# A change to a kernel

A Trainium2 kernel in raw Bass. Each change is traced through the code before it is run; then its result is given, and at the end why.

## The inputs

From the reference program:

~~~python
kernel_name = 'mk_audio_tower_d1_tok_audfeat512_r4_3da636'
_drawn_inputs = setup_inputs
def setup_inputs(seed: int=0):
    np.random.seed(seed)
    _w = jnp.asarray
    def _rec_inputs():
        import jax
        import jax.numpy as jnp
        _rk = jax.random.key(seed)
        x = -0.000392918 + 0.999932 * jax.random.normal(jax.random.fold_in(_rk, 1), (64, 125, 128), jnp.float32)
        return x
    x = _rec_inputs()
    def _L0_tok_setup():
        import jax, jax.numpy as jnp
        import numpy as np
        from jax import lax
        B, T, D = (32, 256, 128)
        UNITS, WINDOW = (128, 3)
        key = jax.random.key(seed)
        k1, k2 = jax.random.split(key)
        x = jax.random.normal(k1, (B, T, D), dtype=jnp.float32)
        kernel = jax.random.normal(k2, (WINDOW, D, UNITS * 3), dtype=jnp.float32) * 0.05
        return {'x': x, 'kernel': kernel}
    _L0_tok_all = _L0_tok_setup()
    _L0_tok_in = {k: v for k, v in _L0_tok_all.items() if k in ('kernel',)}
    del _L0_tok_all
    def _L0_attn_setup():
        import jax, jax.numpy as jnp
        import numpy as np
        BATCH, SEQ, CH, ORDER = (4, 2048, 128, 64)
        def _rtf_kernel(A, B, L):
            C = A.shape[0]
            a = jnp.concatenate([jnp.ones((C, 1), A.dtype), A], axis=-1)
            a_f = jnp.fft.rfft(a, n=L, axis=-1)
            b_f = jnp.fft.rfft(B, n=L, axis=-1)
            return jnp.fft.irfft(b_f / a_f, n=L, axis=-1)
        key = jax.random.key(seed)
        k1, k2, k3 = jax.random.split(key, 3)
        x = jax.random.normal(k1, (BATCH, SEQ, CH), dtype=jnp.float32)
        A = 0.01 * jax.random.normal(k2, (CH, ORDER), dtype=jnp.float32)
        B = 0.01 * jax.random.normal(k3, (CH, ORDER), dtype=jnp.float32)
        h0 = jnp.zeros((1,), dtype=jnp.float32)
        return {'x': x, 'A': A, 'B': B, 'h0': h0}
    _L0_attn_all = _L0_attn_setup()
    _L0_attn_in = {k: v for k, v in _L0_attn_all.items() if k in ('A', 'B', 'h0')}
    del _L0_attn_all
    def _L0_ffn_setup():
        import jax, jax.numpy as jnp
        import numpy as np
        TOP_K = 2
        key = jax.random.key(seed)
        k1, k2, k3, k4 = jax.random.split(key, 4)
        B, S, D, F, E = (4, 128, 128, 512, 16)
        hidden_states = jax.random.normal(k1, (B, S, D), dtype=jnp.float32)
        gate_weight = jax.random.normal(k2, (E, D), dtype=jnp.float32) * 0.02
        w1 = jax.random.normal(k3, (E, F, D), dtype=jnp.float32) * 0.02
        w2 = jax.random.normal(k4, (E, D, F), dtype=jnp.float32) * 0.02
        return {'hidden_states': hidden_states, 'gate_weight': gate_weight, 'w1': w1, 'w2': w2}
    _L0_ffn_all = _L0_ffn_setup()
    _L0_ffn_in = {k: v for k, v in _L0_ffn_all.items() if k in ('gate_weight', 'w1', 'w2')}
    del _L0_ffn_all
    return {'x': x, 'L0_tok_kernel': _L0_tok_in['kernel'], 'L0_attn_A': _L0_attn_in['A'], 'L0_attn_B': _L0_attn_in['B'], 'L0_attn_h0': _L0_attn_in['h0'], 'L0_ffn_gate_weight': _L0_ffn_in['gate_weight'], 'L0_ffn_w1': _L0_ffn_in['w1'], 'L0_ffn_w2': _L0_ffn_in['w2']}
def setup_inputs(seed=0):
    import zlib
    import numpy as np
    out = dict(_drawn_inputs(seed))
    spreads = {}
    factors = {'L0_attn_A': 5.213}
    for name, (base, spread) in spreads.items():
        noise = np.random.default_rng([zlib.crc32(name.encode()), seed]).standard_normal(out[name].shape)
        drawn = base * np.exp(spread * noise) if base else spread * noise
        out[name] = jnp.asarray(drawn.astype(out[name].dtype))
    for name, factor in factors.items():
        out[name] = (out[name] * factor).astype(out[name].dtype)
    return out
~~~

## The kernel

This version passes the check below. Parts that the changes do not touch are left out, as marked.

~~~python
from contextlib import ExitStack
import numpy as np
import concourse.bass as bass
from concourse import mybir
FP32 = mybir.dt.float32
FP32R = mybir.dt.float32r
BF16 = mybir.dt.bfloat16
I32 = mybir.dt.int32
ALU = mybir.AluOpType
ACT = mybir.ActivationFunctionType
AX = mybir.AxisListType
B, TIN, D = 64, 125, 128
WIN = 3
T = TIN - WIN + 1
ORDER = 64
NF = T // 2 + 1
E, FF = 16, 512
EPS = 1e-5
CB = 4
NCH = B // CB
CW = CB * T
XW = CB * TIN
NV = XW - WIN + 1
XBUF = 4
CG = 8
NCG = D // CG
HP = 8
NHP = D // HP
HRES = 12
HLAG = 4
KROW = 256
WARM = 112
HB = 8
NHB = B // HB
QB = 16
NQ = B // QB
QW = QB * E
NORM_POOL = 8
NCHUNK = 2 * NQ
SLOT = 128
NTOK = B * T
NT = (2 * NTOK + E * (SLOT - 1)) // SLOT
UNROLL = 12
GG = 3
GSLOTS = 4
GBUF = GG * GSLOTS
# ... lines 47 to 53 stand in the diff
OG = 4
ON_ACT = 16
PER_Q = ON_ACT // OG
BITS = 8
assert NT % GG == 0 and UNROLL % GBUF == 0 and NT <= 256 and NA <= UNROLLED
def groups():
    last = NT - GG
    return [(n, GG) for n in range(0, last, GG)] + [(n, 1) for n in range(last, NT)]
GROUPS = groups()
EARLY_GROUPS = UNROLLED // GG
SPLIT = 112
EXPO = 32
BIAS = 2.0 ** 23
BIAS_HI = 0x4B000000 >> 7
TROW = 128
NEG = -3.0e38
ARENA = 10128
def match_table():
    s = np.arange(128)
    rows = [(2.0 * (s >> i & 1) - 1) / 2 ** i for i in range(7)]
    rows.append(sum(1.0 - (s >> i & 1) for i in range(7)) / 2 ** 24)
    t = np.zeros((128, OG, 128))
    for r in range(128):
        t[r, r // BITS % OG] = rows[r % BITS]
    return t.reshape(128, OG * 128)
def tables():
    n = np.arange(ORDER, dtype=np.float64)[:, None]
    k = np.arange(NF, dtype=np.float64)[None, :]
    w = 2 * np.pi * k / T
    m = np.arange(T, dtype=np.float64)[None, :]
    half = np.where(np.arange(NF) == 0, 1.0, 2.0)[:, None] / T
    ph = 2 * np.pi * k.T * (T - 1 - m) / T
    out = {
        "dft": np.concatenate([np.cos(w * n), -np.sin(w * n), np.cos(w * (n + 1)), -np.sin(w * (n + 1))], 1),
        "idft": np.concatenate([half * np.cos(ph), -half * np.sin(ph)], 1),
        "route": np.concatenate([
            np.tile(E - np.arange(E)[None, :], (128, 1)),
            (np.arange(128)[:, None] % E == np.arange(E)[None, :]) * 1.0,
            1 + np.arange(128)[:, None] / 128.0,
            2.0 ** (8 * np.arange(NCHUNK)[None, :] + np.arange(128)[:, None] // E - EXPO),
            np.arange(128)[:, None]], 1),
        "match": match_table(),
    }
    return {k: v.astype(np.float32) for k, v in out.items()}
def build(nc, x, wconv, fa, fb, h0, gate, w1, w2, dft, idft, route, match, out, kpad, table):
# ... lines 99 to 105 left out
    with ctx:
# ... lines 107 to 240 left out
        P = [pb(f"P{n}") for n in range(8)]
        PG, PX, PH, PR, PW = P[0:3], P[3], (P[4], P[5]), P[5:7], P[7]
        PK = (P[4], P[7], P[7], P[7])
        PT = P[4]
        PRT = P[5]
        XP = (P[0], P[1], P[2], P[3], P[6], P[7])
        total_at, base_at, count_at, eid_at = P[2][:, 400:401], P[2][:, 402:403], P[2][:, 384:384 + E], P[2][0:1, 408:408 + NB]
        W1_AT, MATCH_AT = {}, {}
        at_ring = 2 * NHB
        for part, q in ((range(0, 4), 0), (range(4, 7), 1), (range(7, E), 2), ((), 3)):
            for m in part:
                W1_AT[m], at_ring = at_ring, at_ring + 1
# ... lines 253 to 312 left out
        xn2_pool = sem("xn2_pool")
        logits_mm = sem("logits_mm")
        route_step = sem("route_step")
        mask_ready = sem("mask_ready")
        diff_ready = sem("diff_ready")
        wgt_ready = sem("wgt_ready")
        onehot = sem("onehot")
        bits_ready = sem("bits_ready")
        ring_read = sem("ring_read")
        ring_mm = sem("ring_mm")
        bits_mm = sem("bits_mm")
        bitsT_ready = sem("bitsT_ready")
        match_ok = sem("match_ok")
        esum_zero = sem("esum_zero")
        code_mm = sem("code_mm")
        idx_ready = sem("idx_ready")
        ends_ready = sem("ends_ready")
        eid_mm = sem("eid_mm")
        eid_ready = sem("eid_ready")
        gathered = [sem(f"gathered{n}") for n in range(EARLY_GROUPS)]
        g_transposed = sem("g_transposed")
        GT_ready = sem("GT_ready")
        expert_mm = sem("expert_mm")
        silu_done = sem("silu_done")
        esum_step = sem("esum_step")
        hsum_mm = sem("hsum_mm")
        y_step = sem("y_step")
        R_ready = sem("R_ready")
        RT_mm = sem("RT_mm")
        RT_high = sem("RT_high")
        mix_mm = sem("mix_mm")
        mixed = sem("mixed")
        RT_low = sem("RT_low")
        sum_high = sem("sum_high")
        sum_low = sem("sum_low")
        y_transposed = sem("y_transposed")
        yh_ready = sem("yh_ready")
        yl_ready = sem("yl_ready")
        xr = x.rearrange("(n b) t d -> n t b d", b=CB)
        w1r = w1.rearrange("e (q p) d -> p e q d", p=128)
        FILT_LAST = 12
        W1_FIRST = 12
# ... lines 355 to 361 stand in the diff
            return bass.AP(kpad.tensor, q * HP * KROW, [[1, 128], [KROW, HP], [1, T]])
        block = ctx.enter_context(nc.Block())
        @block.sync
        def _(sp):
            def load_x(c):
                for lo, hi in ((0, SPLIT), (SPLIT, TIN)):
                    sp.dma_start(xin[lo:hi, c % XBUF], xr[c, lo:hi]).then_inc(x_in[c % XBUF], 16)
            wr = wconv.rearrange("w d n -> d w n")
            def load_wk(g):
                sp.dma_start(wk[:, :, g * D:(g + 1) * D], wr[:, :, g * D:(g + 1) * D]).then_inc(wk_in[g], 16)
            load_x(0)
            load_wk(0)
            load_wk(1)
            load_x(1)
            load_wk(2)
            sp.dma_start(ab[:, 0], fa).then_inc(ab_in, 16)
            sp.dma_start(ab[:, 1], fb).then_inc(ab_in, 16)
            sp.dma_start(dft_sb[:], dft).then_inc(ab_in, 16)
            sp.dma_start(idft_sb[:], idft).then_inc(ab_in, 16)
            sp.dma_start(h0c[:], bass.AP(h0.tensor, 0, [[0, 128], [1, 1]])).then_inc(ab_in, 16)
            sp.dma_start(gate_in[:], gate).then_inc(ab_in, 16)
            for n in range(2, XBUF):
                load_x(n)
            sp.dma_start(route_sb[:], route).then_inc(const_in, 16)
            sp.dma_start(match_in[:], match).then_inc(const_in, 16)
            sp.wait_ge(pool_const, 1)
            sp.dma_start(table[0:TROW, :], zero[:, 0:D]).then_inc(zero_out, 16)
            sp.dma_start(bass.AP(table.tensor, (TROW + T) * D, [[TROW * D, B], [1, (TROW - T) * D]]),
                         zero[0:B, 0:(TROW - T) * D]).then_inc(zero_out, 16)
            def load_piece(q):
                if q >= 2:
                    sp.wait_ge(hank_ready, q - 1)
                sp.dma_start(stage[:, q % 2], hankel(q)).then_inc(stage_in[q % 2], 16)
            for c in range(2, NCH):
                if c + 2 < NCH:
                    sp.wait_ge(x_transposed, c + 3 - XBUF)
                    load_x(c + 2)
                if c == HLAG:
                    sp.wait_ge(kpad_out, 16)
                if c >= HLAG:
                    load_piece(c - HLAG)
            for q in range(NCH - HLAG, NHP):
# ... lines 404 to 416 left out
            def clear(m, lo, hi):
                sp.wait_ge(ring_mm, W1_AT[m] + 1)
# ... lines 419 to 429 left out
            sp.wait_ge(g_transposed, EARLY_GROUPS)
# ... lines 431 to 438 left out
        def _(pool):
# ... lines 440 to 460 left out
            with pool.Fori(0, NCH // 2) as i:
                for k in range(2):
                    rstd(i * 2 + k, k)
            pool.wait_ge(ident_ok, 1)
            nc.gpsimd.tensor_scalar(cmat[:], ident[:], 1.0 / D, None, ALU.subtract).then_inc(pool_const, 1)
            same8 = same_in.unsqueeze(1).to_broadcast([128, 8, E])
            pool.wait_ge(const_in, 32)
            nc.gpsimd.tensor_scalar(matchb[:], match_in[:], 1.0, None, ALU.mult).then_inc(match_ok, 1)
            nc.gpsimd.tensor_scalar(identb[:], ident[:], BIAS, None, ALU.mult)
            nc.gpsimd.tensor_tensor(samef[:].rearrange("p (b e) -> p b e", b=8), same8,
                                    onef[:].rearrange("p (b e) -> p b e", b=8), ALU.mult)
            nc.gpsimd.tensor_tensor(befb[:].rearrange("p (b e) -> p b e", b=8), same8,
                                    trib[:].rearrange("p (b e) -> p b e", b=8), ALU.mult)
            pool.affine_select(out=befe[:].rearrange("p (b e) -> p b e", b=8),
                               in_=onef[:].rearrange("p (b e) -> p b e", b=8), compare_op=ALU.is_gt, fill=0.0,
                               base=0, pattern=[[0, 8], [1, E]], channel_multiplier=-1)
            pool.memset(biasb[:], BIAS)
            pool.memset(below[:], -6.0)
            nc.gpsimd.tensor_scalar(rankb[:], rank_in, 1.0, None, ALU.mult).then_inc(pool_const, 1)
            def norms(g):
                pool.wait_ge(ve2_ready, g + 1)
                qb = slice(g * QB, (g + 1) * QB)
                nc.gpsimd.tensor_tensor(rs2[0:T, qb], ve2[0:T, qb], mhalf[0:T], ALU.pow).then_inc(rstd2, 1)
                pool.wait_ge(rstd2, g + 1)
                for b in range((g + 1) * QB - NORM_POOL, (g + 1) * QB):
                    a = nc.gpsimd.tensor_scalar(XN[0:T, b], H[0:T, b], mm2[0:T, 0, b:b + 1],
                                                rs2[0:T, b:b + 1], ALU.subtract, ALU.mult)
                a.then_inc(xn2_pool, 1)
            norms(0)
            for i in range(7):
                pool.memset(powers[:, i:i + 1], 2 ** i)
            pool.memset(powers[:, 7:8], 2 ** 24).then_inc(pool_const, 1)
            norms(1)
            norms(2)
            norms(3)
            def gather(n, g):
                pool.indirect_dma_start(
                    out=row_of(n), out_offset=None, in_=table[0:(QA * QB + 1) * TROW, :] if n < NA else table[:, :],
                    in_offset=bass.IndirectOffsetOnAxis(ap=idx[:, n:n + 1], axis=0),
                ).then_inc(gathered[g if g < EARLY_GROUPS else (g - EARLY_GROUPS) % GSLOTS], 16)
            pool.wait_ge(idx_ready, 1)
# ... lines 502 to 509 stand in the diff
                    if n == NA:
                        pool.wait_ge(idx_ready, 2)
                    gather(n, g)
            pool.wait_ge(esum_step, NT)
            for i, e in enumerate(in_parts):
                pool.wait_ge(sum_high, i + 1)
                if i >= 2:
                    pool.wait_ge(hsum_mm, in_parts[i - 2] + 1)
                nc.gpsimd.tensor_tensor(suml[:, i % 2], esum[:, e * FF:(e + 1) * FF], sumh[:, i % 2].bitcast(FP32),
                                        ALU.subtract).then_inc(sum_low, 1)
        @block.tensor
        def _(pe):
            def x_transposes(c, k, nth):
                pe.wait_ge(x_in[k], 32 * (nth + 1))
                if not (isinstance(c, int) and c == 0):
                    pe.wait_ge(xl_ready, c)
                for q in range(CB):
                    mm = nc.tensor.transpose(PX[:, q * TIN:(q + 1) * TIN], xin[0:TIN, k, q], ident[0:TIN, 0:TIN])
                mm.then_inc(x_transposed, 1)
            def gate_products(g, k, wpart, xpart, place):
                for w in range(WIN):
                    mm = nc.tensor.matmul(PG[g][:, 0:NV], wpart[:, w, g * D:(g + 1) * D], xpart[:, k, w:w + NV],
                                          start=(place == 0 and w == 0), stop=(place == 2 and w == WIN - 1))
                return mm
            def gates(c, k):
                pe.wait_ge(xl_ready, c + 1)
                for g in range(3):
                    if g == 2 and isinstance(c, int) and c == NCH - 1:
                        h_transposes(c - 1, (c - 1) % 2, False)
                    pe.wait_ge(gate_act, 3 * c - 3 + g + 1)
                    for place, (wpart, xpart) in enumerate(((wh, xh), (wh, xl), (wl, xh))):
                        mm = gate_products(g, k, wpart, xpart, place)
                    mm.then_inc(gate_mm, 1)
            def keep_warm(bank, n):
                for _ in range(n):
                    nc.tensor.matmul(bank[:, 0:128], onef[:], onef[:], start=True, stop=True)
            def h_transposes(c, k, first):
                pe.wait_ge(h_ready, c + 1)
                if not first:
                    pe.wait_ge(H_ready, c - 1)
                for q in range(CB):
                    mm = nc.tensor.transpose(PH[k][0:T, q * D:(q + 1) * D], hT[:, k, q * T:(q + 1) * T], ident[:])
                mm.then_inc(h_transposed, 1)
            def w1_transposes(m):
                e = (m + E // 2) % E
                pe.wait_ge(w1_in[m // (E // 2)], 16)
                pe.wait_ge(ring_read, W1_AT[m] - 1)
                for q in range(4):
                    mm = nc.tensor.transpose(PR[W1_AT[m] % 2][:, q * 128:(q + 1) * 128], w1raw[:, e, q], ident[:])
                mm.then_inc(ring_mm, 1)
            def logits(n):
                pe.wait_ge(ring_read, n + 1)
                bank, at = P[n // 4], (n % 4) * 64
# ... lines 563 to 566 left out
            def x2_transposes(n):
                if n >= 2:
                    pe.wait_ge(ring_read, n - 1)
# ... lines 570 to 581 left out
            def ranks(q):
# ... lines 583 to 585 left out
                for h in range(2):
                    mm = nc.tensor.matmul(P[q][:, h:h + 1], mask[0:T, q, h * 128:(h + 1) * 128], oneb[0:T, 0:1],
# ... lines 588 to 605 left out
                base = P[q][:, 4:6]
# ... lines 607 to 609 left out
                nc.tensor.matmul(P[q][:, 5:6], samef[:], cntP[:, 2 * q:2 * q + 1], start=False, stop=False)
                nc.tensor.matmul(base, befb[:], cntP[:, 2 * q:2 * q + 2], start=False, stop=True).then_inc(base_mm, 1)
            def picks(q):
                pe.wait_ge(OHc_ready, q + 1)
                for n in range(2 * QB):
                    if n >= ON_ACT:
                        pe.wait_ge(onehot, q * ((2 * QB - ON_ACT) // OB) + (n - ON_ACT) // OB + 1)
                    else:
                        pe.wait_ge(ring_read, MATCH_AT[q, n // OG] + 1)
                    b, k = n // 2, n % 2
                    nc.tensor.matmul(P[q][:, QW + b * E:QW + (b + 1) * E], ohl[q % 2][0:T, n],
# ... lines 621 to 627 left out
            def matches(q):
                pe.wait_ge(bitsT_ready, q + 1)
                for a in range(PER_Q):
                    at = MATCH_AT[q, a]
                    pe.wait_ge(ring_read, at - 1)
# ... lines 633 to 635 left out
            def pick_transposes(q):
                pe.wait_ge(V_ready, q + 1)
                for h in range(2):
                    mm = nc.tensor.transpose(P[q][:, h * 128:(h + 1) * 128], Vs[:, h * 128:(h + 1) * 128], ident[:])
# ... lines 640 to 702 left out
                    c = g * CG + j
                    n = WARM if j < CG - 1 else B
                    mm = nc.tensor.matmul(PG[g % 3][0:T, j * B:j * B + n], hank[0:T, c // HP % HRES, c % HP],
                                          XF[0:T, c * B:c * B + n], start=True, stop=True)
                mm.then_inc(conv_mm, 1)
            pe.wait_ge(H_added, NCG)
            pe.wait_ge(gateT_ready, 1)
            pe.wait_ge(pool_const, 4)
            def totals(nth, chunks):
                for c in range(chunks):
                    mm = nc.tensor.matmul(total_at, samef[:], cntP[:, c:c + 1], start=(c == 0), stop=(c == chunks - 1))
                mm.then_inc(total_mm, 1)
            def tile_base(nth):
                pe.wait_ge(tiles_ready, nth)
                nc.tensor.matmul(base_at, befe[:], tilesb[:, nth - 1:nth], start=True, stop=True).then_inc(tile_base_mm, 1)
            def tile_experts(nth, n):
                pe.wait_ge(ends_ready, nth)
                nc.tensor.matmul(eid_at[:, 0:n], onef[0:E - 1, 0:1], ends[:, 0:n], start=True, stop=True).then_inc(eid_mm, 1)
            def codes(nth, bank, HBs, chunks, before):
                pe.wait_ge(eid_ready, nth)
                for c in range(chunks):
                    pe.wait_ge(VT_ready, c + 1)
                    for k, part in enumerate((VTa, VTb)):
                        pe.wait_ge(HB_ready, before + 2 * c + k + 1)
                        mm = nc.tensor.matmul(bank[:, 0:HBs.shape[-1]], part[:, c], HBs[:, k, c],
                                              start=(c == 0 and k == 0), stop=(c == chunks - 1 and k == 1))
                mm.then_inc(code_mm, 1)
            def g_transposes(g, landed, sources):
                pe.wait_ge(landed[0], landed[1])
                if not (isinstance(g, int) and g < 1):
                    pe.wait_ge(GT_ready, g)
                for j, src in enumerate(sources):
                    mm = nc.tensor.transpose(PT[:, j * SLOT:(j + 1) * SLOT], src, ident[:])
                mm.then_inc(g_transposed, 1)
            def transposes_of(g):
                if g >= len(GROUPS):
                    return
                first, count = GROUPS[g]
                slot = g if g < EARLY_GROUPS else (g - EARLY_GROUPS) % GSLOTS
                users = [i for i in range(g + 1) if i == slot or (i >= EARLY_GROUPS and (i - EARLY_GROUPS) % GSLOTS == slot)]
                g_transposes(g, (gathered[slot], 16 * sum(GROUPS[i][1] for i in users)),
                             [row_of(n) for n in range(first, first + count)])
# ... lines 745 to 758 stand in the diff
                if n % UNROLL == 0:
                    last = min(n + UNROLL, NT)
                    pe.load(regs[0:last - n], eid[0:1, n:last])
                g = next(i for i, (first, count) in enumerate(GROUPS) if first <= n < first + count)
                pe.wait_ge(GT_ready, g + 1)
                j = n - GROUPS[g][0]
                expert(n, expert_bank(n), GTs[:, g % 2, j * SLOT:(j + 1) * SLOT], n % UNROLL)
            for q in range(3):
                quarter_logits(q)
            ranks(0)
            quarter_logits(3)
            ranks(1)
            totals(1, 2 * QA)
            for m in range(0, 4):
                w1_transposes(m)
            pe.wait_ge(match_ok, 1)
            bit_transposes(0)
            matches(0)
            tile_base(1)
            for m in range(4, 7):
                w1_transposes(m)
            picks(0)
            pick_transposes(0)
            bit_transposes(1)
            matches(1)
            tile_experts(1, NA)
            picks(1)
            pick_transposes(1)
            for m in range(7, 10):
                w1_transposes(m)
            codes(1, P[4], HBA, 2 * QA, 0)
# ... lines 790 to 810 stand in the diff
            for c in range(NCHUNK):
# ... lines 812 to 830 stand in the diff
                if n in RT_AT:
                    pe.wait_ge(R_ready, 1)
                    h = RT_AT.index(n)
                    if h == 0:
                        pe.wait_ge(ring_read, MATCH_AT[NQ - 1, PER_Q - 1] + 1)
                    else:
                        pe.wait_ge(RT_low, h)
                    for k in range(4):
                        b = (4 * h + k) * HB
                        mm = nc.tensor.transpose(PRT[:, k * T:(k + 1) * T],
                                                 L[0:T, b:b + HB].rearrange("p b e -> p (b e)"), ident[0:T, 0:T])
                    mm.then_inc(RT_mm, 1)
            with pe.Fori(UNROLLED // UNROLL, NT // UNROLL) as i:
                pe.load(regs, eid[0:1, bass.ds(i * UNROLL, UNROLL)])
                for j in range(UNROLL // GG):
                    g = i * (UNROLL // GG) + j
                    slot = (j + 1) % GSLOTS
                    nth = i - UNROLLED // UNROLL + (j + 1) // GSLOTS
                    g_transposes(g + 1, (gathered[slot], 16 * GG * (nth + 2)), rows[slot * GG:(slot + 1) * GG])
                    pe.wait_ge(GT_ready, g + 1)
                    for k in range(GG):
                        expert(i * UNROLL + j * GG + k, XP[(j * GG + k) % len(XP)],
                               GTs[:, j % 2, k * SLOT:(k + 1) * SLOT], j * GG + k)
            for n in range(NT // UNROLL * UNROLL, NT):
                g = next(i for i, (first, count) in enumerate(GROUPS) if first <= n < first + count)
                if n == GROUPS[g][0]:
                    transposes_of(g + 1)
                expert_of(n)
            pe.wait_ge(esum_step, NT)
            for e in range(E):
                if e >= 4:
                    pe.wait_ge(y_step, e - 3)
                if e not in in_parts:
                    nc.tensor.matmul(P[e % 4][:, :], onef[:], esum[:, e * FF:(e + 1) * FF],
                                     start=True, stop=True).then_inc(hsum_mm, 1)
                else:
                    k = in_parts.index(e) % 2
                    pe.wait_ge(sum_low, in_parts.index(e) + 1)
                    nc.tensor.matmul(P[e % 4][:, :], oner[:], sumh[:, k], start=True, stop=False)
                    nc.tensor.matmul(P[e % 4][:, :], oner[:], suml[:, k], start=False, stop=True).then_inc(hsum_mm, 1)
            pe.wait_ge(y_step, E + 1)
            for n in range(2):
                mm = nc.tensor.transpose(P[4 + n][:, 0:128], yrep.rearrange("p b e -> p (b e)"), ident[:])
            mm.then_inc(y_transposed, 1)
            keep_warm(P[6], 5)
            pe.wait_ge(RT_low, 2)
            for n in range(2 * NHB):
# ... lines 878 to 882 left out
                for place, (rpart, ypart) in enumerate(((RTh, yh), (RTl, yh), (RTh, yl))):
                    if n < 2 and place == 2:
                        pe.wait_ge(yl_ready, n + 1)
                    mm = nc.tensor.matmul(P[n % 4][0:T, :], rpart[:, n // 8, n // 2 % 4],
# ... lines 887 to 890 left out
        def _(act):
            def gate_acts(c, k, first):
                for g, (dst, func) in enumerate(((zg, ACT.Tanh), (fg, ACT.Sigmoid), (og, ACT.Sigmoid))):
                    if g == 2 and isinstance(c, int) and c == NCH - 1:
# ... lines 895 to 905 left out
            def copy_H(c, k):
                act.wait_ge(h_transposed, c + 1)
                nc.scalar.copy(H[0:T, bass.ds(c * CB, CB)].rearrange("p b c -> p (b c)") if not isinstance(c, int)
                               else H[0:T, c * CB:(c + 1) * CB].rearrange("p b c -> p (b c)"),
                               PH[k][0:T, :]).then_inc(H_ready, 1)
            def copy_w1T(m):
                e = (m + E // 2) % E
                act.wait_ge(ring_mm, W1_AT[m] + 1)
# ... lines 914 to 916 left out
                nc.scalar.copy(w1T[:, e * FF:(e + 1) * FF], PR[W1_AT[m] % 2][:, :]).then_inc(ring_read, 1)
            def filters(q, k, nth):
                act.wait_ge(stage_in[k], 16 * (nth + 1))
                if isinstance(q, int):
# ... lines 921 to 975 left out
            def copy_x2T(n):
# ... lines 977 to 979 left out
                nc.scalar.copy(x2T[:, n % 2].rearrange("p b t -> p (b t)"), PR[n % 2][:, 0:4 * T]).then_inc(ring_read, 1)
            def code_OH(q):
                act.wait_ge(mask_ready, q + 1)
                if q == 0:
                    act.wait_ge(const_in, 32)
                if q >= 2:
                    act.wait_ge(pick_mm, 2 * QB * (q - 1))
                nc.scalar.mul(OHc[0:T, q % 2], OH[0:T, q].rearrange("p k b e -> p (k b e)"),
                              code_t[0:T]).then_inc(OHc_ready, 1)
            def copy_V(q):
# ... lines 990 to 992 left out
                nc.scalar.copy(Vs[:], P[q][:, QW:2 * QW]).then_inc(V_ready, 1)
# ... lines 994 to 998 left out
            def low_onehots(q):
                for a in range(PER_Q):
                    act.wait_ge(ring_mm, MATCH_AT[q, a] + 1)
                    if q >= 2:
                        act.wait_ge(pick_mm, 2 * QB * (q - 2) + (a + 1) * OG)
                    nc.scalar.activation(ohl[q % 2][0:T, a * OG:(a + 1) * OG].rearrange("p n s -> p (n s)"),
                                         PR[MATCH_AT[q, a] % 2][0:T, :], ACT.Relu,
                                         bias=below[0:T]).then_inc(ring_read, 1)
            mine = [b for b in range(B) if b % QB < QB - NORM_POOL]
            per = len(mine) // NQ
            for n in range(7):
                copy_x2T(n)
            for n in range(7, 12):
                for b in mine[2 * (n - 7):2 * (n - 6)]:
                    if b < QB:
                        norm2(b)
                copy_x2T(n)
            for n in range(12, 16):
                if n == 14:
                    code_OH(0)
                for b in mine[per + 2 * (n - 12):per + 2 * (n - 11)]:
                    norm2(b)
                copy_x2T(n)
            code_OH(1)
            for m in range(0, 4):
                copy_w1T(m)
            copy_bits(0)
            low_onehots(0)
            for m in range(4, 7):
                copy_w1T(m)
            copy_V(0)
            copy_bits(1)
            low_onehots(1)
            copy_V(1)
            for m in range(7, E):
                copy_w1T(m)
            def copy_GT(g, bank, done, count=GG):
                act.wait_ge(g_transposed, g + 1)
                if done is not None:
                    act.wait_ge(expert_mm, done)
                nc.scalar.copy(GTs[:, bank, 0:count * SLOT], PT[:, 0:count * SLOT]).then_inc(GT_ready, 1)
            def copy_of(g):
                if g < len(GROUPS):
                    copy_GT(g, g % 2, sum(GROUPS[g - 2]) if g >= 2 else None, GROUPS[g][1])
            def silu(n, bank):
                act.wait_ge(expert_mm, n + 1)
# ... lines 1045 to 1083 stand in the diff
                if n in RT_AT:
                    h = RT_AT.index(n)
                    act.wait_ge(RT_mm, h + 1)
                    nc.scalar.copy(xh[:, h, 0:4 * T], PRT[:, 0:4 * T]).then_inc(RT_high, 1)
            with act.Fori(UNROLLED // UNROLL, NT // UNROLL) as i:
                for j in range(UNROLL // GG):
                    g = i * (UNROLL // GG) + j
                    copy_GT(g + 1, (j + 1) % 2, i * UNROLL + j * GG)
                    for k in range(GG):
                        silu(i * UNROLL + j * GG + k, XP[(j * GG + k) % len(XP)])
            for n in range(NT // UNROLL * UNROLL, NT):
                g = next(i for i, (first, count) in enumerate(GROUPS) if first <= n < first + count)
                if n == GROUPS[g][0]:
                    copy_of(g + 1)
                silu_of(n)
            nc.scalar.copy(oner[:], onef[:])
            act.wait_ge(esum_step, NT)
            for i, e in enumerate(in_parts):
                if i >= 2:
                    act.wait_ge(hsum_mm, in_parts[i - 2] + 1)
                nc.scalar.copy(sumh[:, i % 2], esum[:, e * FF:(e + 1) * FF]).then_inc(sum_high, 1)
            act.wait_ge(y_transposed, 1)
            for b in range(HB):
                nc.scalar.mul(yh[:, b], P[4][:, 0:128], bmask[:, b:b + 1]).then_inc(yh_ready, 1)
        @block.vector
        def _(dve):
            v = nc.vector
            def moments(st, m, ve, done, count, ready):
                v.tensor_tensor(m[:, 1], st[:, :, 1], st[:, :, 4], ALU.subtract)
                v.tensor_tensor(m[:, 2], st[:, :, 2], st[:, :, 5], ALU.add)
                v.tensor_tensor(m[:, 0], st[:, :, 1], st[:, :, 4], ALU.add).then_inc(done, 1)
                dve.wait_ge(done, count + 1)
                v.scalar_tensor_tensor(out=m[:, 1], in0=m[:, 1], scalar=0.25, in1=m[:, 1],
                                       op0=ALU.mult, op1=ALU.mult)
                v.tensor_scalar(m[:, 2], m[:, 2], 1.0 / D, EPS, ALU.mult, ALU.add).then_inc(done, 1)
                dve.wait_ge(done, count + 2)
                v.tensor_scalar(m[:, 0], m[:, 0], 0.5, None, ALU.mult).then_inc(done, 1)
                v.tensor_tensor(ve, m[:, 1], m[:, 2], ALU.add).then_inc(ready, 1)
            def cell(c, k):
                dve.wait_ge(gate_act, 3 * c + 3)
                v.scalar_tensor_tensor(out=cc[:, k], in0=fg[:, k], scalar=-1.0, in1=zg[:, k],
                                       op0=ALU.add, op1=ALU.mult).then_inc(cell_step, 1)
# ... lines 1126 to 1130 left out
                if not (isinstance(c, int) and c < 2):
                    dve.wait_ge(h_transposed, c - 1)
                v.tensor_tensor(hT[:, k], cc[:, k], og[:, k], ALU.mult).then_inc(h_ready, 1)
            def H_of(c, q):
                at = c * CB + q
                return H[0:T, at] if isinstance(at, int) else H[0:T, bass.ds(at, 1)].rearrange("p a c -> p (a c)")
# ... lines 1137 to 1143 left out
            def norm(c, k):
                dve.wait_ge(rstd1, c + 1)
                for q in range(CB):
                    at = c * CB + q
                    dst = XC[0:T, :, at] if isinstance(at, int) else XC[0:T, :, bass.ds(at, 1)].rearrange("p c a -> p (c a)")
# ... lines 1149 to 1259 left out
            def top2(q, between):
# ... lines 1261 to 1269 left out
                given = P[q][0:T, 0:QW].rearrange("p (b e) -> p b e", b=QB)
# ... lines 1271 to 1285 left out
            def counts(q):
                dve.wait_ge(count_mm, q + 1)
                v.tensor_copy(cntP[:, 2 * q:2 * q + 2], P[q][:, 0:2]).then_inc(count_ready, 1)
            def places(q):
# ... lines 1290 to 1295 left out
                bits = P[q][:, 4:6].bitcast(I32)
# ... lines 1297 to 1318 left out
            def placed(q):
                dve.wait_ge(VT_mm, q + 1)
                for h in range(2):
                    c = 2 * q + h
                    src = P[q][:, h * 128:(h + 1) * 128]
# ... lines 1324 to 1390 left out
            regs = [dve.alloc_register(f"dve_expert{k}") for k in range(UNROLL)]
            def accumulate(n, bank, reg):
                e = dve.snap(regs[reg], min_val=0, max_val=E - 1)
                dve.wait_ge(silu_done, n + 1)
                if not (isinstance(n, int) and n == 0):
                    dve.wait_ge(esum_step, n)
                at = esum[:, bass.ds(e * FF, FF)]
                v.tensor_tensor(at, at, bank[:, :], ALU.add).then_inc(esum_step, 1)
            def add_tile(n):
                if n == 0:
                    dve.wait_ge(esum_zero, 64)
                if n % UNROLL == 0:
                    last = min(n + UNROLL, NT)
                    dve.load(regs[0:last - n], eid[0:1, n:last])
                accumulate(n, expert_bank(n), n % UNROLL)
            top2(1, more_stats(3))
            for b in range(3 * QB + (4 * 11 + 2) // 3, 4 * QB):
                bn(b)
            counts(1)
            moments2(3)
            places(0)
            tile_counts(1)
            low_onehots(0, 0)
            low_onehots(0, 1)
            first_list()
            shift(2)
            places(1)
            places_in_list(2 * QA, ALU.is_ge)
            low_onehots(1, 0)
            low_onehots(1, 1)
            for c in range(2 * QA):
                tile_onehots(HBA, c)
            dve.wait_ge(ends_ready, 1)
            experts_of_tiles(1, 0, NA)
            placed(0)
            placed(1)
            index_list(1, P[4], 0, NA)
            shift(3)
            top2(2, nothing)
            counts(2)
            def between(i):
                if i == 5:
# ... lines 1433 to 1445 stand in the diff
            dve.wait_ge(total_mm, 2)
# ... lines 1447 to 1470 stand in the diff
            by_quarter = [a[0:T].rearrange("p (q b) e -> p q b e", q=NQ) for a in (L, Ltmp)]
            for k, dst in enumerate(by_quarter):
                w = wgt[0:T, 1 + k].rearrange("p (q b) -> p q b", q=NQ).unsqueeze(3).to_broadcast([T, NQ, QB, E])
                step(v.tensor_tensor(dst, OH[0:T, :, k], w, ALU.mult))
                add_tile(16 + k)
            v.tensor_tensor(L[0:T], L[0:T], Ltmp[0:T], ALU.add).then_inc(R_ready, 1)
            for n in range(18, UNROLLED):
                add_tile(n)
                if n in RT_AT:
                    h = RT_AT.index(n)
                    dve.wait_ge(RT_high, h + 1)
                    v.tensor_tensor(xl[:, h, 0:4 * T], PRT[:, 0:4 * T], xh[:, h, 0:4 * T].bitcast(FP32),
                                    ALU.subtract).then_inc(RT_low, 1)
            with dve.Fori(UNROLLED // UNROLL, NT // UNROLL) as i:
                dve.load(regs, eid[0:1, bass.ds(i * UNROLL, UNROLL)])
                for k in range(UNROLL):
                    accumulate(i * UNROLL + k, XP[k % len(XP)], k)
            for n in range(NT // UNROLL * UNROLL, NT):
                add_tile(n)
            dve.wait_ge(w2_in, 16)
            for e in range(E):
                dve.wait_ge(hsum_mm, e + 1)
                if e >= 2:
                    dve.wait_ge(y_step, e - 1)
                v.tensor_tensor_reduce(out=junk[e % 2], in0=w2_sb[:, e], in1=P[e % 4][:, :], scale=1.0, scalar=0.0,
                                       op0=ALU.mult, op1=ALU.add, accum_out=y[:, e:e + 1]).then_inc(y_step, 1)
            dve.wait_ge(y_step, E)
            v.tensor_tensor(yrep[:], y.unsqueeze(1).to_broadcast([128, HB, E]),
                            small[:, 1].unsqueeze(1).to_broadcast([128, HB, E]), ALU.mult).then_inc(y_step, 1)
            dve.wait_ge(y_transposed, 1)
            for b in range(HB):
                dve.wait_ge(yh_ready, b + 1)
                a = v.scalar_tensor_tensor(out=yl[:, b], in0=P[5][:, 0:128], scalar=bmask[:, b:b + 1],
                                           in1=yh[:, b].bitcast(FP32), op0=ALU.mult, op1=ALU.subtract)
                if b % 4 == 3:
                    a.then_inc(yl_ready, 1)
            for n in range(2 * NHB):
                dve.wait_ge(mix_mm, n + 1)
                hv = H[0:T, 4 * n:4 * (n + 1)].rearrange("p b c -> p (b c)")
                v.tensor_tensor(hv, P[n % 4][0:T, :], hv, ALU.add).then_inc(mixed, 1)
_INS = ["x", "L0_tok_kernel", "L0_attn_A", "L0_attn_B", "L0_attn_h0", "L0_ffn_gate_weight", "L0_ffn_w1", "L0_ffn_w2"]
# ... lines 1512 to 1529 left out
~~~

## The check

Each version is built for the chip and then run in the instruction-level simulator with its race detector on. The run must end, and the outputs must be finite and agree with the reference within bounds. A version can fail by a data race, a semaphore race, a deadlock, NaN or inf, wrong values, a read of memory that it has not written, or a refusal by the build. The simulator fills memory that was never written with NaN and refuses most reads of bytes that still belong to an earlier tile. The race detector takes semaphore waits and drains, with what follows from them, as order. Queue order serves between TensorE's matmuls and transposes, except in the row-tile case below; on another engine it does not order a compute instruction's write after an earlier compute instruction's read, whatever the distance. It also counts as data races, when nothing orders them, two engines on one PSUM bank and 32-partition quadrant, reads included; two matmuls from different row tiles of one tiling mode into one bank and quadrant; and two Pool instructions in which different Q7 cores both read or both write the same 16 partitions, the cores being counted from each operand's start partition. A wait on an engine's compute instruction covers its earlier compute instructions. Most reads of SBUF or PSUM bytes last written under another tensor's name are refused, padding included.

## Change 1, to the kernel above

~~~diff
--- before.py
+++ after.py
@@ -47,7 +47,6 @@
 QA = 2
 NA = -(-(2 * QA * QB * T - E * (SLOT - 1)) // SLOT)
 NB = NT - NA
-NEARLY = 12
 UNROLLED = 4 * UNROLL
 OUT_OF_LIST = 999.0
 OB = 8
@@ -355,7 +354,7 @@
         RT_AT = (23, 26)
         in_parts = list(range(3, E, 2))
         def expert_bank(n):
-            return P[n % 2] if n < NEARLY else XP[(n - NEARLY) % len(XP)]
+            return XP[n % len(XP)]
         def row_of(n):
             return XN[:, n] if n < UNROLLED else rows[(n - UNROLLED) % GBUF]
         def hankel(q):
@@ -502,8 +501,8 @@
             pool.wait_ge(table_out[0], 2 * QA * 16)
             pool.wait_ge(zero_out, 32)
             for g, (first, count) in enumerate(GROUPS):
-                if g >= EARLY_GROUPS + GSLOTS:
-                    pool.wait_ge(g_transposed, g - GSLOTS + 1)
+                if g >= EARLY_GROUPS:
+                    pool.wait_ge(g_transposed, g - (GSLOTS if g >= EARLY_GROUPS + GSLOTS else EARLY_GROUPS) + 1)
                 for n in range(first, first + count):
                     if n == QA * QB:
                         pool.wait_ge(table_out[1], 2 * (NQ - QA) * 16)
@@ -745,14 +744,12 @@
             regs = [pe.alloc_register(f"pe_expert{k}") for k in range(UNROLL)]
             def expert(n, bank, stat, reg):
                 e = pe.snap(regs[reg], min_val=0, max_val=E - 1)
-                if not isinstance(n, int) or n >= NEARLY + len(XP):
+                if not isinstance(n, int) or n >= len(XP):
                     pe.wait_ge(esum_step, n - 5)
-                elif n == NEARLY + 4:
+                elif n == 4:
                     pe.wait_ge(ring_read, MATCH_AT[NQ - 1, PER_Q - 1] + 1)
-                elif n == NEARLY + 5:
+                elif n == 5:
                     pe.wait_ge(idx_ready, 2)
-                elif 2 <= n < NEARLY + 2:
-                    pe.wait_ge(esum_step, n - 1)
                 nc.tensor.matmul(bank[:, :], stat, w1T[:, bass.ds(e * FF, FF)],
                                  start=True, stop=True).then_inc(expert_mm, 1)
             def expert_of(n):
@@ -790,21 +787,11 @@
             for m in range(10, E):
                 w1_transposes(m)
             ranks(2)
-            pe.wait_ge(ring_read, W1_AT[E - 1] + 1)
-            transposes_of(0)
-            transposes_of(1)
-            expert_of(0)
-            expert_of(1)
             bit_transposes(2)
             matches(2)
-            expert_of(2)
             picks(2)
             pick_transposes(2)
-            expert_of(3)
             ranks(3)
-            transposes_of(2)
-            expert_of(4)
-            expert_of(5)
             bit_transposes(3)
             matches(3)
             pe.wait_ge(VT_ready, 6)
@@ -812,19 +799,13 @@
                 nc.tensor.matmul(count_at, spread(c, 128), samef[:, 0:E], start=(c == 0), stop=(c == NCHUNK - 1))
             totals(2, NCHUNK)
             tile_base(2)
-            expert_of(6)
-            expert_of(7)
             picks(3)
             pick_transposes(3)
             tile_experts(2, NB)
-            transposes_of(3)
-            expert_of(8)
-            expert_of(9)
             codes(2, P[7], HBB, NCHUNK, 4 * QA)
-            expert_of(10)
-            transposes_of(4)
-            expert_of(11)
-            for n in range(NEARLY, UNROLLED):
+            pe.wait_ge(ring_read, W1_AT[E - 1] + 1)
+            transposes_of(0)
+            for n in range(UNROLLED):
                 if n % GG == 0:
                     transposes_of(n // GG + 1)
                 expert_of(n)
@@ -1045,39 +1026,23 @@
                 nc.scalar.activation(bank[:, :], bank[:, :], ACT.Silu).then_inc(silu_done, 1)
             def silu_of(n):
                 silu(n, expert_bank(n))
-            code_OH(2)
-            copy_of(0)
             for b in mine[2 * per:3 * per]:
                 norm2(b)
-            copy_of(1)
-            silu_of(0)
-            silu_of(1)
+            code_OH(2)
             copy_bits(2)
             low_onehots(2)
-            silu_of(2)
             copy_V(2)
-            silu_of(3)
             for b in mine[3 * per:4 * per]:
                 norm2(b)
             code_OH(3)
-            copy_of(2)
-            silu_of(4)
-            silu_of(5)
             copy_bits(3)
             low_onehots(3)
-            silu_of(6)
-            silu_of(7)
             copy_V(3)
-            copy_of(3)
-            silu_of(8)
-            silu_of(9)
-            silu_of(10)
-            copy_of(4)
-            silu_of(11)
             act.wait_ge(diff_ready, 2)
             nc.scalar.activation(wgt[0:T, 1], wgt[0:T, 0], ACT.Sigmoid)
             nc.scalar.activation(wgt[0:T, 2], wgt[0:T, 0], ACT.Sigmoid, scale=-1.0).then_inc(wgt_ready, 1)
-            for n in range(NEARLY, UNROLLED):
+            copy_of(0)
+            for n in range(UNROLLED):
                 if n % GG == 0:
                     copy_of(n // GG + 1)
                 silu_of(n)
@@ -1433,13 +1398,9 @@
                     places(2)
                 if i in (7, 9):
                     low_onehots(2, (i - 7) // 2)
-                if i in (8, 10):
-                    add_tile((i - 8) // 2)
             top2(3, between)
             counts(3)
             v.tensor_tensor(wgt[0:T, 0], mx[0:T, 0], mx[0:T, 1], ALU.subtract).then_inc(diff_ready, 1)
-            add_tile(2)
-            add_tile(3)
             places(3)
             placed(2)
             low_onehots(3, 0)
@@ -1447,24 +1408,18 @@
             step(v.tensor_scalar(small[:, 0], count_at, 1.0, None, ALU.max))
             tile_counts(2)
             low_onehots(3, 1)
-            add_tile(4)
             second_list()
             places_in_list(NCHUNK, ALU.is_lt)
-            add_tile(5)
             dve.wait_ge(code_mm, 1)
             for c in range(NCHUNK):
-                if c == 4:
-                    add_tile(6)
                 tile_onehots(HBB, c)
             experts_of_tiles(2, NA, NB)
-            add_tile(7)
             placed(3)
-            add_tile(8)
             index_list(2, P[7], NA, NB)
             dve.wait_ge(diff_ready, 1)
             v.tensor_tensor(wgt[0:T, 0], wgt[0:T, 0], rs2[0:T], ALU.mult).then_inc(diff_ready, 1)
             step(v.reciprocal(small[:, 1], small[:, 0]))
-            for n in range(9, 16):
+            for n in range(16):
                 add_tile(n)
             dve.wait_ge(wgt_ready, 1)
             dve.wait_ge(pick_mm, 2 * QB * NQ)
~~~

### Trace

1. Hunks in order.
 - `NEARLY` removed.
 - `expert_bank` becomes `XP[n % 6]` for every static tile: banks P0, P1, P2, P3, P6, P7.
 - Pool gathers: groups 16 to 19 now also wait on `g_transposed`.
 - PE `expert`: waits keyed to 4, 5 and `len(XP)`; the `2 <= n` wait is gone.
 - PE order: tiles 0 to 9 and `transposes_of(0..3)` move behind `codes(2, ...)`.
 - ACT order: `copy_of` and `silu_of` move behind `wgt_ready`; `code_OH(2)` goes after the third quarter's `norm2`.
 - DVE order: `add_tile(0..8)` move behind `index_list(2, ...)`, as `range(16)`.

2. Sizes. NTOK = 7872 and NT = 17776 // 128 = 138. NA = ceil(5840 / 128) = 46, NB = 92. UNROLLED = 48, EARLY_GROUPS = 16, GSLOTS = 4. Static tiles run to 47, then the dynamic loop runs from i = 4 to 10, tiles 48 to 131, and the tail covers 132 to 137.

3. Do the three engines agree on banks across the loop border? The loop uses `XP[(j * GG + k) % len(XP)]`; tile 48 takes XP[0]. The new static rule gives tile 47 XP[5], and tail tile 132 gives 132 % 6 = 0. PE, ACT and DVE all call `expert_bank`. The cycle is unbroken.

4. Bank reuse. Tile 6 writes P0 after `esum_step >= 1`, so tile 0's add has read P0. Tile 7 needs 2, tile 11 needs 6, tile 47 needs 42 (tile 41 had the same bank). Each wait names exactly the previous user. DVE adds after ACT's in-place Silu through `silu_done`, so ACT is covered as well.

5. Tiles 0 to 3 now write P0 to P3 with no wait of their own. Can an older reader still be in one of those banks? PE has passed `codes(2, P[7], HBB, NCHUNK, ...)`, which waits `VT_ready >= c + 1` up to 8. `placed` covers two chunks per quarter (the passing `pe.wait_ge(VT_ready, 6)` stands after three quarters' worth), so 8 means `placed(3)`, the last DVE reader of P3. A wait on a DVE instruction covers its earlier ones, so `placed(0..2)`, `places(3)` and `top2(3)` are covered too. ACT's `copy_V(3)` is covered by `V_ready` in `pick_transposes(3)`.

6. P2 has more fields: `count_at`, `total_at`, `base_at`, `eid_at`. DVE reads count_at in the `small[:, 0]` step, the base in `second_list`, and the experts in `experts_of_tiles(2, NA, NB)`. The last signals `eid_ready`, and `codes` begins with `pe.wait_ge(eid_ready, nth)` at nth = 2. Tile 2 is therefore later than all of these reads.

7. P6 and P7. Tile 4 uses P6, which is PR[1] of the ring. Its wait is `ring_read >= MATCH_AT[NQ - 1, PER_Q - 1] + 1`, the ring's last entry. Tile 5 uses P7, where `codes(2)` left its result; `idx_ready >= 2` follows `index_list(2, P[7], ...)`. Both waits moved together with their banks. The ring's own order of users is unchanged, because no expert tile ever took a ring place.

8. PT is P4. `transposes_of(0)` writes it after `gathered[0] >= 48`. Those gathers waited `idx_ready >= 1`, produced by the `index_list(1, P[4], ...)` read. `bit_transposes(0)` on P4 precedes that code product. No later non-transpose user of P4 occurs before the y transposes.

9. Semaphore reuse: `gathered[0]` serves group 0 and then group 16. Could group 16's increments meet PE's wait for 48? Previously PE consumed the early groups early. Now Pool could reach group 16 once idx_ready is 2 while PE was still before its first transpose. The new wait gives g = 16: `g_transposed >= 16 - 16 + 1 = 1`; g = 19: 4. Group 0 transposed means PE's wait on `gathered[0]` has passed. For g = 20 the value is 17, so group 16 is consumed. Slot 0's next wait is 96, matching `16 * GG * (nth + 2)` at nth = 0, which the loop uses for slots (j+1)%4 in turn. The race is closed by that line.

10. Does that wait create a cycle? Pool reaches it after gathers 46 and 47, which need `idx_ready >= 2`. That needs `codes(2)` and DVE, neither of which needs Pool's groups 16 onward. PE then transposes group 0 from gathers already issued. No cycle.

11. GTs pipeline on PE and ACT. ACT: `copy_of(0)`, then at n = 0 `copy_of(1)` and silu 0, 1, 2, at n = 3 `copy_of(2)` with `expert_mm >= 3`. PE: `transposes_of(0)`, at n = 0 `transposes_of(1)` waits GT_ready 1, experts 0 to 2, then `transposes_of(2)` waits GT_ready 2. At n = 6 ACT's group 3 needs `expert_mm >= 6`; PE has issued tiles 0 to 5, where tile 5's idx_ready comes from DVE before its adds. At n = 45 the group 16 transposes need gathers guarded by g_transposed 1. All advance.

12. ACT waits `diff_ready >= 2` before `copy_of(0)`. DVE gives the second increment before `add_tile(0)`, and nothing on DVE up to there waits on `silu_done`. DVE then waits `wgt_ready`, which ACT signals before any silu. PE at n = 23 waits `R_ready`, which needs adds through 17 only. No cycle.

13. ACT's swap: `norm2` of quarter 2 needs that quarter's statistics. DVE and Pool have `moments2(3)` and `norms(3)` early, ahead of the top2(2) work, and Pool does not wait on `OHc_ready`. `code_OH(2)` still feeds `picks(2)` by `OHc_ready`.

14. Incidental orders lost: removed `add_tile` calls carried `esum_step` waits, which ordered DVE against itself. Is anything printed dependent on them? The in-place `wgt` product has `dve.wait_ge(diff_ready, 1)`; `small` uses `step`; `tile_onehots(HBB, c)` follows `code_mm`. Picks(2) formerly followed expert 2's wait, but quarters 0 and 1 run `picks` through the same `OHc_ready`, `ring_read`, `onehot` waits without any expert. The bodies of `second_list`, `tile_onehots` and `places_in_list` are left out, so their scratch reuse cannot be read directly.

15. Register loads. DVE loads eid[0:12] after `code_mm >= 1`, which follows `eid_ready`; the load for 36 to 47 comes after `index_list(2)`. PE's loads follow `eid_ready >= 2`. `esum` zeroing is still awaited at n = 0. XN rows 0 to 47 still wait `table_out` before the gathers, and row 46 onward `idx_ready >= 2`.

16. Weighing. No printed line gives a fault. The riskiest new access is tile 3's unguarded write of P3 (with P2 beside it), closed by `pe.wait_ge(VT_ready, c + 1)` and `eid_ready` inside `codes(2)`; the riskiest semaphore is `gathered[0]`, closed by the new Pool wait. The residue is DVE scratch ordering in left-out bodies. The forecast is that the version passes, with the same tile sums in the same order.

Verdict before the run: it passes the check (chance of passing: 86 in 100).

### Result

The version passed the check. It also gave the right result on a Trainium2 chip.

## Why change 1 passed

A near version failed with a semaphore race:

~~~text
SemaphoreRace: Pool (I-443) increments semaphore 185:gathered0 from 48 to 64 and is not ordered after PE (I-2271)'s wait for it >= 48, which can be met by Pool (I-297) (incremented it to 16), Pool (I-300) (incremented it to 32), Pool (I-303) (incremented it to 48) and also by Pool (I-300) (incremented it to 32), Pool (I-303) (incremented it to 48) and this update: on hardware the wait may pass after either.
~~~

From that version to this one:

~~~diff
--- before.py
+++ after.py
@@ -502,6 +502,6 @@
             pool.wait_ge(zero_out, 32)
             for g, (first, count) in enumerate(GROUPS):
-                if g >= EARLY_GROUPS + GSLOTS:
-                    pool.wait_ge(g_transposed, g - GSLOTS + 1)
+                if g >= EARLY_GROUPS:
+                    pool.wait_ge(g_transposed, g - (GSLOTS if g >= EARLY_GROUPS + GSLOTS else EARLY_GROUPS) + 1)
                 for n in range(first, first + count):
                     if n == QA * QB:
~~~

The place most easily broken is `gathered[0]`, which serves group 0 (tiles 0 to 2, count 48) and then group 16 (tiles 48 to 50).

Before the change, PE ran `transposes_of(0)` to `transposes_of(3)` ahead of `codes(2, ...)`. DVE's second `idx_ready` follows those codes, and Pool waits for it at `n == NA`, tile 46. So PE's waits on all four reused semaphores had passed before tile 48 was gathered. The change moves the transposes behind `codes(2, ...)`, and that protection is lost.

The new Pool line restores it: groups 16 to 19 wait for `g_transposed >= 1` to `4`, and group 20 for 17. Group 0's transposes stand after PE's wait for 48, so their completion orders that wait before group 16's first increment.

The near version guards only `g >= EARLY_GROUPS + GSLOTS`, from group 20 on. Its message names the missing case: Pool takes `gathered0` from 48 to 64, unordered after PE's wait for 48, which three of the four increments could meet. The rule is the message's. The Trainium skill page "DMA: Bandwidth & Descriptors" supports the hazard: DMAs sharing a semaphore can fill a count before the earlier one has landed. The near version on a chip: not run.

The trace in hindsight. The forecast was right. Step 9 decided it: the shared `gathered[0]`, closed by the wait for `g_transposed >= 1`. Its wording is loose in one place: "Slot 0's next wait is 96, matching `16 * GG * (nth + 2)` at nth = 0". The value 96 is right, but for slot 0 it comes from `transposes_of(16)`, 16 times six gathers; the loop reaches slot 0 at j = 3 with nth = 1 and waits for 144. "Previously PE consumed the early groups early" is true but leaves out the chain through `codes(2, ...)` and `idx_ready` at tile 46. Steps 5, 6, 7, 8, 13 and 14 rest partly on left-out bodies: `placed`, `second_list`, `experts_of_tiles`, `index_list`, the bank of `bit_transposes`, quarter 2's statistics, and DVE scratch. The pass settles those doubts for the checker.

To carry over. When consumer waits are moved later on one engine, check each semaphore that a later group reuses: find what ordered the next increment after the earlier wait, or after the increments which that wait counted, and whether that chain survives the move.
